# Staggering the last two activation loads through the first layer's block loop, with the statistics engine's waits split to match

A Trainium2 kernel in raw Bass, reviewed for correctness before it was run.

## The reference

~~~python
import numpy as np
import jax
import jax.numpy as jnp
def _softmax(x, axis=-1):
    return jax.nn.softmax(x, axis=axis)
def _gelu(x):
    return jax.nn.gelu(x, approximate=True)
def _silu(x):
    return jax.nn.silu(x)
def _sigmoid(x):
    return jax.nn.sigmoid(x)
def _layernorm(x, axis=-1, eps=1e-05):
    m = jnp.mean(x, axis=axis, keepdims=True)
    v = jnp.var(x, axis=axis, keepdims=True)
    return (x - m) / jnp.sqrt(v + eps)
def _scatter_add(tgt, idx, src, axis=0):
    return tgt.at[idx].add(src)
def _segment_sum(src, seg, n):
    return jax.ops.segment_sum(src, seg, n)
kernel_name = 'mk_xattn_ffn_d2_seqx_r4_1d689b'
def setup_inputs(seed: int=0):
    np.random.seed(seed)
    _w = jnp.asarray
    def _rec_inputs():
        import jax
        import jax.numpy as jnp
        _rk = jax.random.key(seed)
        x = -0.0003929 + 0.9999 * jax.random.normal(jax.random.fold_in(_rk, 1), (4, 1024, 256), jnp.float32)
        _lenS = 1024 - jax.random.randint(jax.random.fold_in(_rk, 7), (4,), 0, max(1, 1024 // 4) + 1, jnp.int32)
        _lenS2 = 77 - jax.random.randint(jax.random.fold_in(_rk, 8), (4,), 0, max(1, 77 // 4) + 1, jnp.int32)
        _ctx_1024P = jax.random.normal(jax.random.fold_in(_rk, 11), (4, 16, 256), jnp.float32)
        _ctx_1024c = jax.random.dirichlet(jax.random.fold_in(_rk, 511), 0.3 * jnp.ones((16,), jnp.float32), (4, 77))
        _ctx_1024t = jnp.einsum('bsk,bkd->bsd', _ctx_1024c, _ctx_1024P)
        _ctx_1024t = _ctx_1024t * jax.lax.rsqrt(jnp.mean(jnp.square(_ctx_1024t)) + 1e-12) * 0.953939
        ctx_1024 = 0.00208318 + 0.999174 * (_ctx_1024t + 0.3 * jax.random.normal(jax.random.fold_in(_rk, 611), (4, 77, 256), jnp.float32))
        _validS = jnp.arange(1024)[None, :] < _lenS[:, None]
        _validS2 = jnp.arange(77)[None, :] < _lenS2[:, None]
        _causal = jnp.tril(jnp.ones((1024, 1024), dtype=bool))
        mask_BxSxS2_ff0 = jnp.where(jnp.ones((4, 1024, 77), dtype=bool), 0.0, -1000000000.0).astype(jnp.float32)
        return (x, ctx_1024, mask_BxSxS2_ff0)
    x, ctx_1024, mask_BxSxS2_ff0 = _rec_inputs()
    def _L0_xattn_setup():
        import jax, jax.numpy as jnp
        import numpy as np
        NUM_HEADS = 16
        DIM = 256
        key = jax.random.key(seed)
        ks = jax.random.split(key, 12)
        B, N, T, C = (4, 1024, 77, DIM)
        s = 1.0 / np.sqrt(C)
        return {'hidden_states': jax.random.normal(ks[0], (B, N, C), jnp.float32), 'encoder_hidden_states': jax.random.normal(ks[1], (B, T, C), jnp.float32), 'attention_mask': jnp.zeros((B, N, T), jnp.float32), 'Wq': jax.random.normal(ks[2], (C, C), jnp.float32) * s, 'bq': jnp.zeros((C,), jnp.float32), 'Wk': jax.random.normal(ks[3], (C, C), jnp.float32) * s, 'bk': jnp.zeros((C,), jnp.float32), 'Wv': jax.random.normal(ks[4], (C, C), jnp.float32) * s, 'bv': jnp.zeros((C,), jnp.float32), 'Wo': jax.random.normal(ks[5], (C, C), jnp.float32) * s, 'bo': jnp.zeros((C,), jnp.float32)}
    _L0_xattn_all = _L0_xattn_setup()
    _L0_xattn_in = {k: v for k, v in _L0_xattn_all.items() if k in ('Wq', 'bq', 'Wk', 'bk', 'Wv', 'bv', 'Wo', 'bo')}
    del _L0_xattn_all
    def _L0_ffn_setup():
        import jax, jax.numpy as jnp
        import numpy as np
        B, T, D_MODEL = (4, 512, 256)
        N_EXPERTS, TOP_K, D_EXPERT = (6, 2, 128)
        QUANT_TEMP = 0.3
        _ANCHOR_IDS = [63, 6, 0, 18, 45, 27]
        def _q6_idx_to_vertex(idx):
            bits = [idx >> 5 - b & 1 for b in range(6)]
            return [2.0 * b - 1.0 for b in bits]
        def _anchors():
            return jnp.asarray(np.array([_q6_idx_to_vertex(i) for i in _ANCHOR_IDS], dtype=np.float32))
        def _router(x, proj_w, anchors, routing_temp):
            z = jnp.einsum('btd,ed->bte', x, proj_w)
            q = jnp.tanh(z / QUANT_TEMP)
            dot = jnp.einsum('btd,ed->bte', q, anchors)
            hamming = (6.0 - dot) * 0.5
            logits = -hamming / jnp.clip(routing_temp, 0.1)
            topk_logits, topk_idx = jax.lax.top_k(logits, TOP_K)
            topk_w = jax.nn.softmax(topk_logits, axis=-1)
            onehot = jax.nn.one_hot(topk_idx, N_EXPERTS, dtype=x.dtype)
            expert_weights = jnp.einsum('btke,btk->bte', onehot, topk_w)
            return (expert_weights, q)
        key = jax.random.key(seed)
        k_x, k_p, k_w1, k_w2 = jax.random.split(key, 4)
        x = jax.random.normal(k_x, (B, T, D_MODEL), dtype=jnp.float32)
        proj_w = jax.random.normal(k_p, (6, D_MODEL), dtype=jnp.float32) * 0.02
        anchors = _anchors()
        routing_temp = jnp.array(1.0, dtype=jnp.float32)
        s1 = 1.0 / np.sqrt(D_MODEL)
        s2 = 1.0 / np.sqrt(D_EXPERT)
        w1 = jax.random.uniform(k_w1, (N_EXPERTS, D_MODEL, D_EXPERT), jnp.float32, -s1, s1)
        w2 = jax.random.uniform(k_w2, (N_EXPERTS, D_EXPERT, D_MODEL), jnp.float32, -s2, s2)
        return {'x': x, 'proj_w': proj_w, 'anchors': anchors, 'routing_temp': routing_temp, 'w1': w1, 'w2': w2}
    _L0_ffn_all = _L0_ffn_setup()
    _L0_ffn_in = {k: v for k, v in _L0_ffn_all.items() if k in ('proj_w', 'anchors', 'routing_temp', 'w1', 'w2')}
    del _L0_ffn_all
    def _L1_xattn_setup():
        import jax, jax.numpy as jnp
        import numpy as np
        D_MODEL = 256
        N_HEAD = 16
        D_HEAD = D_MODEL // N_HEAD
        key = jax.random.key(seed)
        ks = jax.random.split(key, 6)
        B, L, M = (2, 512, 512)
        q = jax.random.normal(ks[0], (B, L, D_MODEL), dtype=jnp.float32)
        kv = jax.random.normal(ks[1], (B, L, D_MODEL), dtype=jnp.float32)
        mem = jax.random.normal(ks[2], (B, M, D_MODEL), dtype=jnp.float32)
        s = 1.0 / np.sqrt(D_MODEL)
        w_q = jax.random.normal(ks[3], (D_MODEL, D_MODEL), dtype=jnp.float32) * s
        w_kv = jax.random.normal(ks[4], (D_MODEL, 2 * D_HEAD), dtype=jnp.float32) * s
        w_concat = jax.random.normal(ks[5], (D_MODEL, D_MODEL), dtype=jnp.float32) * s
        return {'q': q, 'kv': kv, 'mem': mem, 'w_q': w_q, 'w_kv': w_kv, 'w_concat': w_concat}
    _L1_xattn_all = _L1_xattn_setup()
    _L1_xattn_in = {k: v for k, v in _L1_xattn_all.items() if k in ('w_q', 'w_kv', 'w_concat')}
    del _L1_xattn_all
    def _L1_ffn_setup():
        import jax, jax.numpy as jnp
        import numpy as np
        MANT_BITS = 8
        _PWL_X = jnp.linspace(-4.0, 4.0, 33, dtype=jnp.float32)
        _PWL_Y = 0.5 * _PWL_X * (1.0 + jax.lax.erf(_PWL_X / jnp.sqrt(jnp.float32(2.0))))
        def float2fix(x, mantissa_bits):
            s = jnp.float32(2.0 ** mantissa_bits)
            q = jnp.round(x * s) / s
            return x + jax.lax.stop_gradient(q - x)
        def pwlin_gelu_basic(x, mantissa_bits_in, mantissa_bits_out):
            xq = float2fix(x, mantissa_bits_in)
            y = jnp.interp(xq, _PWL_X, _PWL_Y)
            y = jnp.where(xq > 4.0, xq, jnp.where(xq < -4.0, jnp.float32(0.0), y))
            return float2fix(y, mantissa_bits_out)
        key = jax.random.key(seed)
        k_x, k_w1, k_b1, k_w2, k_b2 = jax.random.split(key, 5)
        dim, ff_dim = (256, 1024)
        B, S = (32, 128)
        sc1 = 1.0 / np.sqrt(dim)
        sc2 = 1.0 / np.sqrt(ff_dim)
        return {'x': jax.random.normal(k_x, (B, S, dim), dtype=jnp.float32), 'w1': jax.random.uniform(k_w1, (dim, ff_dim), jnp.float32, -sc1, sc1), 'b1': jax.random.uniform(k_b1, (ff_dim,), jnp.float32, -sc1, sc1), 'w2': jax.random.uniform(k_w2, (ff_dim, dim), jnp.float32, -sc2, sc2), 'b2': jax.random.uniform(k_b2, (dim,), jnp.float32, -sc2, sc2)}
    _L1_ffn_all = _L1_ffn_setup()
    _L1_ffn_in = {k: v for k, v in _L1_ffn_all.items() if k in ('w1', 'b1', 'w2', 'b2')}
    del _L1_ffn_all
    return {'x': x, 'ctx_1024': ctx_1024, 'mask_BxSxS2_ff0': mask_BxSxS2_ff0, 'L0_xattn_Wq': _L0_xattn_in['Wq'], 'L0_xattn_bq': _L0_xattn_in['bq'], 'L0_xattn_Wk': _L0_xattn_in['Wk'], 'L0_xattn_bk': _L0_xattn_in['bk'], 'L0_xattn_Wv': _L0_xattn_in['Wv'], 'L0_xattn_bv': _L0_xattn_in['bv'], 'L0_xattn_Wo': _L0_xattn_in['Wo'], 'L0_xattn_bo': _L0_xattn_in['bo'], 'L0_ffn_proj_w': _L0_ffn_in['proj_w'], 'L0_ffn_anchors': _L0_ffn_in['anchors'], 'L0_ffn_routing_temp': _L0_ffn_in['routing_temp'], 'L0_ffn_w1': _L0_ffn_in['w1'], 'L0_ffn_w2': _L0_ffn_in['w2'], 'L1_xattn_w_q': _L1_xattn_in['w_q'], 'L1_xattn_w_kv': _L1_xattn_in['w_kv'], 'L1_xattn_w_concat': _L1_xattn_in['w_concat'], 'L1_ffn_w1': _L1_ffn_in['w1'], 'L1_ffn_b1': _L1_ffn_in['b1'], 'L1_ffn_w2': _L1_ffn_in['w2'], 'L1_ffn_b2': _L1_ffn_in['b2']}
def reference(x, ctx_1024, mask_BxSxS2_ff0, L0_xattn_Wq, L0_xattn_bq, L0_xattn_Wk, L0_xattn_bk, L0_xattn_Wv, L0_xattn_bv, L0_xattn_Wo, L0_xattn_bo, L0_ffn_proj_w, L0_ffn_anchors, L0_ffn_routing_temp, L0_ffn_w1, L0_ffn_w2, L1_xattn_w_q, L1_xattn_w_kv, L1_xattn_w_concat, L1_ffn_w1, L1_ffn_b1, L1_ffn_w2, L1_ffn_b2):
    import jax
    import jax.numpy as jnp
    def _L0_xattn_ref(hidden_states, encoder_hidden_states, attention_mask, Wq, bq, Wk, bk, Wv, bv, Wo, bo):
        import jax, jax.numpy as jnp
        import numpy as np
        NUM_HEADS = 16
        DIM = 256
        B, N, C = hidden_states.shape
        T = encoder_hidden_states.shape[1]
        H = NUM_HEADS
        D = C // H
        q = (hidden_states @ Wq.T + bq).reshape(B, N, H, D).transpose(0, 2, 1, 3)
        k = (encoder_hidden_states @ Wk.T + bk).reshape(B, T, H, D).transpose(0, 2, 1, 3)
        v = (encoder_hidden_states @ Wv.T + bv).reshape(B, T, H, D).transpose(0, 2, 1, 3)
        scale = 1.0 / jnp.sqrt(jnp.asarray(D, q.dtype))
        scores = jnp.einsum('bhnd,bhtd->bhnt', q, k) * scale + attention_mask[:, None, :, :]
        attn = jax.nn.softmax(scores, axis=-1)
        out = jnp.einsum('bhnt,bhtd->bhnd', attn, v)
        out = out.transpose(0, 2, 1, 3).reshape(B, N, C)
        return out @ Wo.T + bo
    def _L0_ffn_ref(x, proj_w, anchors, routing_temp, w1, w2):
        import jax, jax.numpy as jnp
        import numpy as np
        B, T, D_MODEL = (4, 512, 256)
        N_EXPERTS, TOP_K, D_EXPERT = (6, 2, 128)
        QUANT_TEMP = 0.3
        _ANCHOR_IDS = [63, 6, 0, 18, 45, 27]
        def _q6_idx_to_vertex(idx):
            bits = [idx >> 5 - b & 1 for b in range(6)]
            return [2.0 * b - 1.0 for b in bits]
        def _anchors():
            return jnp.asarray(np.array([_q6_idx_to_vertex(i) for i in _ANCHOR_IDS], dtype=np.float32))
        def _router(x, proj_w, anchors, routing_temp):
            z = jnp.einsum('btd,ed->bte', x, proj_w)
            q = jnp.tanh(z / QUANT_TEMP)
            dot = jnp.einsum('btd,ed->bte', q, anchors)
            hamming = (6.0 - dot) * 0.5
            logits = -hamming / jnp.clip(routing_temp, 0.1)
            topk_logits, topk_idx = jax.lax.top_k(logits, TOP_K)
            topk_w = jax.nn.softmax(topk_logits, axis=-1)
            onehot = jax.nn.one_hot(topk_idx, N_EXPERTS, dtype=x.dtype)
            expert_weights = jnp.einsum('btke,btk->bte', onehot, topk_w)
            return (expert_weights, q)
        expert_weights, q = _router(x, proj_w, anchors, routing_temp)
        h = jax.nn.gelu(jnp.einsum('btd,edh->bteh', x, w1))
        out = jnp.einsum('bteh,ehd,bte->btd', h, w2, expert_weights)
        return out
    def _L1_xattn_ref(q, kv, mem, w_q, w_kv, w_concat):
        import jax, jax.numpy as jnp
        import numpy as np
        D_MODEL = 256
        N_HEAD = 16
        D_HEAD = D_MODEL // N_HEAD
        B, L, D = q.shape
        c = jnp.concatenate([mem, kv], axis=1)
        qh = (q @ w_q).reshape(B, L, N_HEAD, D_HEAD).transpose(0, 2, 1, 3)
        kvp = c @ w_kv
        k, v = (kvp[..., :D_HEAD], kvp[..., D_HEAD:])
        attn_score = jnp.einsum('bhid,bjd->bhij', qh, k) / np.sqrt(D_HEAD)
        attn_prob = jax.nn.softmax(attn_score, axis=-1)
        out = jnp.einsum('bhij,bjd->bhid', attn_prob, v)
        out = out.transpose(0, 2, 1, 3).reshape(B, L, D)
        return out @ w_concat
    def _L1_ffn_ref(x, w1, b1, w2, b2):
        import jax, jax.numpy as jnp
        import numpy as np
        MANT_BITS = 8
        _PWL_X = jnp.linspace(-4.0, 4.0, 33, dtype=jnp.float32)
        _PWL_Y = 0.5 * _PWL_X * (1.0 + jax.lax.erf(_PWL_X / jnp.sqrt(jnp.float32(2.0))))
        def float2fix(x, mantissa_bits):
            s = jnp.float32(2.0 ** mantissa_bits)
            q = jnp.round(x * s) / s
            return x + jax.lax.stop_gradient(q - x)
        def pwlin_gelu_basic(x, mantissa_bits_in, mantissa_bits_out):
            xq = float2fix(x, mantissa_bits_in)
            y = jnp.interp(xq, _PWL_X, _PWL_Y)
            y = jnp.where(xq > 4.0, xq, jnp.where(xq < -4.0, jnp.float32(0.0), y))
            return float2fix(y, mantissa_bits_out)
        h = jnp.einsum('bsd,df->bsf', x, w1) + b1
        h = float2fix(h, MANT_BITS)
        h = pwlin_gelu_basic(h, MANT_BITS, MANT_BITS)
        h = float2fix(h, MANT_BITS)
        out = jnp.einsum('bsf,fd->bsd', h, w2) + b2
        return float2fix(out, MANT_BITS)
    x = x + _L0_xattn_ref(_layernorm(x, axis=-1), ctx_1024, mask_BxSxS2_ff0, L0_xattn_Wq, L0_xattn_bq, L0_xattn_Wk, L0_xattn_bk, L0_xattn_Wv, L0_xattn_bv, L0_xattn_Wo, L0_xattn_bo)
    x = x + _L0_ffn_ref(_layernorm(x, axis=-1), L0_ffn_proj_w, L0_ffn_anchors, L0_ffn_routing_temp, L0_ffn_w1, L0_ffn_w2)
    x = x + _L1_xattn_ref(_layernorm(x, axis=-1), ctx_1024, ctx_1024, L1_xattn_w_q, L1_xattn_w_kv, L1_xattn_w_concat)
    x = x + _L1_ffn_ref(_layernorm(x, axis=-1), L1_ffn_w1, L1_ffn_b1, L1_ffn_w2, L1_ffn_b2)
    return x
_drawn_inputs = setup_inputs
def setup_inputs(seed=0):
    import zlib
    import numpy as np
    out = dict(_drawn_inputs(seed))
    spreads = {'L0_xattn_bq': (0.0, 0.34),
     'L0_xattn_bk': (0.0, 0.8),
     'L0_xattn_bv': (0.0, 0.1),
     'L0_xattn_bo': (0.0, 0.1)}
    factors = {'L1_ffn_b1': 5.934, 'L1_ffn_b2': 4.239}
    for name, (base, spread) in spreads.items():
        noise = np.random.default_rng([zlib.crc32(name.encode()), seed]).standard_normal(out[name].shape)
        drawn = base * np.exp(spread * noise) if base else spread * noise
        out[name] = jnp.asarray(drawn.astype(out[name].dtype))
    for name, factor in factors.items():
        out[name] = (out[name] * factor).astype(out[name].dtype)
    return out
~~~

## The kernel before

This version passed the check below.

Parts that the change does not touch are left out, as marked.

~~~python
import concourse.bass as bass
from concourse import mybir
from contextlib import ExitStack
F32 = mybir.dt.float32
F32R = mybir.dt.float32r
I32 = mybir.dt.int32
I16 = mybir.dt.int16
U16 = mybir.dt.uint16
ALU = mybir.AluOpType
ACT = mybir.ActivationFunctionType
AX = mybir.AxisListType
B, S, D = 4, 1024, 256
T = 77
H, DH = 16, 16
P = 128
N = 512
NT = N // P
BLOCKS = B * S // N
C = D // P
HC = H // C
PAIRS = HC // 2
E, DE = 6, 128
F = 1024
FC = F // P
EPS = 1e-5
TO_256TH = 1.5 * 2.0 ** 15
SEGMENT = 0.25
FIXED_ONE = 2.0 ** 18
TO_FIXED = 1.5 * 2.0 ** 33
ROWS = 3 * 32 + 2
LOW = P - ROWS
SPLIT = T + T - LOW
BT = B * T
LN_EXP, LN_ATT1, LN_FFN = BLOCKS, 2 * BLOCKS, 3 * BLOCKS
SBUF = 16512
# ... lines 36 to 43 left out
class Norm:
# ... lines 45 to 69 left out
    def moments(self, dve, n):
        nc = self.nc
        for t in range(NT):
            nc.vector.bn_stats(self.stats[:, t, :], self.tile(n, t)).then_inc(self.stats_ready, 1)
# ... lines 74 to 88 left out
    def norm(self, act, n, tiles=range(NT)):
        if 0 in tiles:
            need(act, self.turned, C * n)
            act.wait_ge(self.shift_ready, n + 1)
        first = 1 if n >= LN_FFN else 0
        for t in tiles:
            last = self.nc.scalar.activation(self.xn[:, t:t + 1, first:], self.tile(n, t)[:, :, first:], ACT.Identity,
                                             bias=self.shift[:, t, :], scale=self.rstd[:, t, :])
        if NT - 1 in tiles:
            last.then_inc(self.normed, 1)
    def constant_feature(self, act):
# ... lines 100 to 133 left out
class Attention:
# ... lines 135 to 202 left out
    def stack_queries(self, sp, G, c):
        need(sp, self.scores, H * (G - 1))
        pairs = slice(c * PAIRS, (c + 1) * PAIRS)
        sp.wait_ge(self.qh_ready, C * G + c + 1)
        for k in range(2):
# ... lines 208 to 235 left out
    def add_bias(self, pool, G):
        pool.wait_ge(self.norm.normed, G + 1)
        for k in range(2):
            start = G * NT + 2 * k
            tiles = self.norm.x[:, start:start + 2, :]
            self.nc.gpsimd.tensor_tensor(tiles, tiles, self.bo[:].unsqueeze(1).to_broadcast([P, 2, D]), ALU.add).then_inc(self.biased, 1)
            pool.wait_ge(self.biased, 2 * G + k + 1)
    def leading(self, act, G, c):
# ... lines 244 to 296 left out
    def add(self, dve, G, k):
# ... lines 298 to 300 left out
        start = G % BLOCKS * NT + 2 * k
        tiles = self.norm.x[:, start:start + 2, :]
        self.nc.vector.tensor_tensor(tiles, tiles, self.W[k][:, :].rearrange("p (t d) -> p t d", t=2),
                                     ALU.add).then_inc(self.added, 1)
    def queries(self, pe, layer, G, c):
        pe.wait_ge(self.norm.xl_ready, C * self.ln(G) + C)
        self.norm.project(self.W[c][:, :], layer.wqh, layer.wql, slice(c * P, (c + 1) * P), self.xh, self.xl).then_inc(self.q_done, 1)
    def max_unit(self, pe, layer, G, u, banks):
        t, c, half = u // 4, u % 4 // 2, u % 2
# ... lines 310 to 314 left out
        bank = banks[u % len(banks)][:, 0:4 * T]
        tile = slice(t * P, (t + 1) * P)
        keys = layer.kblk[:, c % layer.kc, self.batch(G), 4 * half:4 * half + 4, :]
        last = self.nc.tensor.matmul(bank, self.qh[:, c, tile], keys, start=True, stop=not layer.masked)
# ... lines 319 to 327 left out
    def score(self, pe, layer, G, i):
# ... lines 329 to 338 left out
        b = self.batch(G)
        rows = slice(0, P if layer.masked else ROWS)
        last = self.nc.tensor.matmul(out, layer.kst[rows, layer.stack(c * HC + 2 * k + par), b * T:(b + 1) * T],
                                     self.qst[rows, self.slot(G), c * PAIRS + k, :], start=True, stop=not layer.masked)
# ... lines 343 to 354 left out
    def output(self, pe, layer, G, k):
        nc = self.nc
        pe.wait_ge(self.ol_ready, C * (G + 1))
        for t in range(2):
            tile = slice((2 * k + t) * P, (2 * k + t + 1) * P)
            for c in range(C):
                for a, w in ((self.oh, layer.woh), (self.oh, layer.wol), (self.ol, layer.woh)):
# ... lines 362 to 365 left out
class Experts:
    POOLED = (3, 5)
    R = 3
# ... lines 369 to 509 left out
    def add(self, dve, g, e, halves=range(2)):
        for k in halves:
            dve.wait_ge(self.out_done, 2 * (E * g + e) + k + 1)
            need(dve, self.added, 2 * (E * g + e) + k - 1)
            for t in range(2):
                tile = self.norm.tile(g, 2 * k + t)
# ... lines 516 to 519 left out
    def project(self, pe, g):
        pe.wait_ge(self.norm.xl_ready, C * (LN_EXP + g + 1))
        need(pe, self.q_ready, g)
        self.norm.project(self.RZ[0:E, :], self.ph, self.pl, slice(0, E), self.xh[g % 2], self.xl[g % 2]).then_inc(self.z_done, 1)
    def compare(self, pe, g):
        pe.wait_ge(self.q_ready, g + 1)
# ... lines 526 to 530 left out
    def hidden(self, pe, g, e):
        pe.wait_ge(self.norm.xl_ready, C * (LN_EXP + g + 1))
        need(pe, self.hh_ready, E * g + e - 1)
        self.norm.project(self.HID[e % 2][:, :], self.w1h, self.w1l, slice(e * DE, (e + 1) * DE), self.xh[g % 2],
                          self.xl[g % 2]).then_inc(self.hid_done, 1)
    def output(self, pe, g, e, halves=range(2)):
        self.wait_rest(pe, g, e)
        for k in halves:
            need(pe, self.added, 2 * (E * g + e - 1) + k + 1)
            for t in range(2):
                tile = slice((2 * k + t) * P, (2 * k + t + 1) * P)
                for j, (a, w) in enumerate(((self.hh, self.w2h), (self.hh, self.w2l), (self.hl, self.w2h))):
                    last = self.nc.tensor.matmul(self.OUT[k][:, t * D:(t + 1) * D], a[:, e % self.R, tile], w[:, e, :],
                                                 start=(j == 0), stop=(j == 2))
            last.then_inc(self.out_done, 1)
class FeedForward:
    R = 4
    ON_DVE = (1, 4)
    def __init__(self, nc, sem, place, norm, ps, m):
# ... lines 550 to 561 left out
        R = self.R
# ... lines 563 to 654 left out
    def add(self, dve, g, k):
        dve.wait_ge(self.r_ready, 2 * g + k + 1)
        start = g * NT + 2 * k
        tiles = self.norm.x[:, start:start + 2, :]
        rounded = self.OUT[2 * (g % 2) + k][:, :].rearrange("p (t d) -> p t d", t=2)
        self.nc.vector.scalar_tensor_tensor(tiles, rounded, TO_256TH, tiles, ALU.subtract, ALU.add).then_inc(self.added, 1)
    def hidden(self, pe, k):
        g, c = divmod(k, FC)
        pe.wait_ge(self.norm.xl_ready, C * (LN_FFN + g + 1))
        need(pe, self.fixed_ready, k - 1)
        cols = slice(c * P, (c + 1) * P)
        self.norm.project(self.HID[k % 2][:, :], self.w1h, self.w1l, cols, self.xh[g % 2],
                          self.xl[g % 2]).then_inc(self.hid_done, 1)
# ... lines 668 to 676 left out
        for t in range(NT):
            for a, w in ((self.yh, self.w2h), (self.yh, self.w2l), (self.yl, self.w2h)):
                last = nc.tensor.matmul(self.OUT[2 * (g % 2) + t // 2][:, t % 2 * D:(t % 2 + 1) * D],
                                        a[:, k % self.R, t * P:(t + 1) * P], w[:, c, :], start=False,
                                        stop=(c == FC - 1 and t % 2 == 1 and a is self.yl))
        last.then_inc(self.used, 1)
def memory_map():
    m = {"x": 0, "ident": 32768, "ctx": 33280, "hsel": 35744, "msel": 35776, "norm": 35808, "weights": 40224, "mx": 48416,
         "cols": 48672, "zero": 48704, "rden": 48736}
    m.update({"qst": 48864, "pt": 81632, "ut": 98016, "o32": 102112, "ot": 106208, "oh": 110304, "ol": 114400, "qh": 118496,
              "ql": 122592, "xh": 126688, "xl": 130784, "mt": 134880})
    z = 136928
    l0 = {"kblk": z, "kst": z + 19712, "vall": z + 39424, "wqh": z + 47616, "wql": z + 49664, "woh": z + 61952,
          "wol": z + 64000, "kt": m["oh"], "kh": m["oh"] + 2464, "kl": m["oh"] + 4928}
    m.update({"mraw": z + 51712, "mh": z + 53760, "ml": z + 55808, "mm": z + 57856, "bo": z + 66048,
              "id5": z + 68608, "klowf": z + 70176, "rows": z + 70816, "ones_row": z + 72864, "id5f": z + 73184})
    m.update({"ew1h": z, "ew1l": z + 6144, "ew2raw": z + 12288, "exh0": z + 47616, "exl0": z + 51712, "ehh": z + 19712,
              "ehl": z + 25856, "eq": z + 12288, "router": z + 70176, "exh1": z + 39424, "exl1": z + 43520,
              "ew2h": m["qst"], "ew2l": m["qst"] + 6144, "eh": m["qst"] + 12288})
    l1 = {"wqh": z + 14336, "wql": z + 16384, "woh": z + 32000, "wol": z + 34048, "kst": z + 36096, "vall": z + 38560,
          "kblk": z + 55808, "kt": z + 65664, "kh": z + 66912, "kl": z + 68160}
    m.update({"fw1h": z, "frow0": z + 8192, "fbias2": z + 12288, "fw1l": z + 18432, "frows": z + 26624, "fsegment": z + 31744,
              "fw2h": z + 39072, "fw2l": z + 47264, "fxh0": z + 65664, "fxl0": z + 69760, "fones": z + 73856,
              "fg0": m["qst"] + 16384, "fg1": m["qst"] + 24576, "ffixed": m["xh"], "fxh1": m["qh"], "fxl1": m["ql"],
              "fyh": m["qst"], "fyl": m["qst"] + 8192, "frise": m["weights"], "fpart": m["weights"] + 4096, "fy": z + 8192})
    return m, l0, l1
def build(nc, d, out):
    m, at0, at1 = memory_map()
    place = Places(nc)
    with ExitStack() as stack:
        def sem(n):
            return stack.enter_context(nc.semaphore(n))
        ps = [stack.enter_context(nc.psum_tensor(f"bank{i}", [P, N], F32)) for i in range(8)]
        x = place.at("x", m["x"], [P, BLOCKS * NT, D], F32)
        ident = place.at("ident", m["ident"], [P, P], F32)
        ctx = place.at("ctx", m["ctx"], [P, C, BT], F32)
        hsel, msel = place.at("hsel", m["hsel"], [P, HC], F32), place.at("msel", m["msel"], [P, 2], F32)
        weights = place.at("weights", m["weights"], [P, C * F], F32)
        norm = Norm(nc, sem, place, x, ident, m["norm"])
        att = Attention(nc, sem, place, norm, ps, m)
        l0, l1 = Layer(place, "l0_", True, at0), Layer(place, "l1_", False, at1)
        ex = Experts(nc, sem, place, norm, ps, m)
        ff = FeedForward(nc, sem, place, norm, ps, m)
        klowf = place.at("klowf", m["klowf"], [P, 2, T], F32)
        id5f = place.at("id5f", m["id5f"], [P, 5 * T], F32)
        rows = place.at("rows", m["rows"], [1, D], F32)
        ones_row = place.at("ones_row", m["ones_row"], [1, T], F32)
        def raw(start, width):
            return weights[:, start:start + C * width].rearrange("p (c n) -> p c n", c=C)
        def rows_of(w):
            return w.rearrange("(c p) n -> p c n", p=P)
        wk0, wv0, wq0, wo0 = (raw(C * D * k, D) for k in range(4))
        ew1 = raw(0, E * DE)
        wk1, wv1, wq1, wo1 = raw(0, P), raw(C * P, DH), raw(C * (P + DH), D), raw(C * (P + DH + D), D)
        fw1 = raw(0, F)
        fw2 = weights[:].rearrange("p (c d) -> p c d", d=D)
        x0_in, x1_in, x2_in, xr_in = sem("x0_in"), sem("x1_in"), sem("x2_in"), sem("xr_in")
        k_in, q_in, c_in, vo_in = sem("k_in"), sem("q_in"), sem("c_in"), sem("vo_in")
        cleared = sem("cleared")
        kst_clear, kst_const = sem("kst_clear"), sem("kst_const")
        v_clear, pt_clear = sem("v_clear"), sem("pt_clear")
        id5_ready, wqh_ready, wql_ready = sem("id5_ready"), sem("wqh_ready"), sem("wql_ready")
        woh_ready, wol_ready = sem("woh_ready"), sem("wol_ready")
        k_done, v_done, v_ready = sem("k_done"), sem("v_done"), sem("v_ready")
        kt_chain, kt_ready = sem("kt_chain"), sem("kt_ready")
        kblk_ready, kblk_more, kst_in = sem("kblk_ready"), sem("kblk_more"), [sem(f"kst_in{c}") for c in range(C)]
        l1_in, l1_clear, k1_done, kt1_ready, kv1_taken = sem("l1_in"), sem("l1_clear"), sem("k1_done"), sem("kt1_ready"), sem("kv1_taken")
        kl1_ready, kblk1_ready, kst1_in, kst1_const = sem("kl1_ready"), sem("kblk1_ready"), sem("kst1_in"), sem("kst1_const")
        wh1_ready, wl1_ready = sem("wh1_ready"), sem("wl1_ready")
        ALL_EXP = 2 * E * BLOCKS
        UNITS1 = {1: (0,), 2: (1,), 3: (2,), 4: (3,), 5: (4, 5), 6: (6, 7), 7: (8, 9), 9: (10,), 10: (11,), 11: (14, 15)}
        FIRST_MAX = (ps[2], ps[3], ps[6], ps[7])
        FIRST_MAX1 = (ps[6], ps[7], ps[2], ps[3])
        with nc.Block() as block:
            @block.sync
            def _(sp):
                sp.dma_start(x[:, 0:NT, :], d["x"][:, 0:NT, :]).then_inc(x0_in, 16)
                sp.dma_start(ident[:], d["ident"]).then_inc(q_in, 16)
                sp.dma_start(wq0, rows_of(d["wq0"])).then_inc(q_in, 16)
                sp.dma_start(klowf[96:P, :, :], d["low"]).then_inc(c_in, 16)
                sp.dma_start(id5f[:], d["ident5"]).then_inc(c_in, 16)
                att.load_mask(sp, 0, d["mask"])
                sp.dma_start(x[:, NT:2 * NT, :], d["x"][:, NT:2 * NT, :]).then_inc(x1_in, 16)
                sp.dma_start(x[:, 2 * NT:4 * NT, :], d["x"][:, 2 * NT:4 * NT, :]).then_inc(x2_in, 16)
                att.stack_low(sp, 0)
                sp.wait_ge(kst_clear, 1)
                sp.wait_ge(kt_ready, 1)
                for c in range(C):
                    for par in range(2):
                        for k, part in enumerate((l0.kh, l0.kl, l0.kh)):
                            sp.dma_start(l0.kst[32 * k + 16 * par:32 * k + 16 * par + 16, c * HC + par:(c + 1) * HC:2, :].bitcast(F32),
                                         part[64 * par:64 * par + 64, c, :].bitcast(F32)).then_inc(kst_in[c], 16)
                    att.stack_queries(sp, 0, c)
                    if c == 0:
                        att.load_mask(sp, 1, d["mask"])
                for b in range(2, B):
                    tiles = slice(2 * b * NT, 2 * (b + 1) * NT)
                    sp.dma_start(x[:, tiles, :], d["x"][:, tiles, :]).then_inc(xr_in, 16)
                for G in range(BLOCKS):
                    n = G + 1
                    if n < BLOCKS:
                        att.stack_low(sp, n)
                        for c in range(C):
                            att.stack_queries(sp, n, c)
                        if n + 1 < BLOCKS:
                            att.load_mask(sp, n + 1, d["mask"])
                        att.stack_maxima(sp, n)
                    if G == 1:
                        sp.wait_ge(wql_ready, 1)
                        sp.wait_ge(wol_ready, 1)
                        sp.wait_ge(v_done, 2)
                        sp.dma_start(ew1, rows_of(d["moe_w1"])).then_inc(ex.w1_in, 16)
                    if G == 2:
                        sp.wait_ge(v_done, 2)
                        sp.wait_ge(id5_ready, 1)
                        sp.wait_ge(kst_const, 2)
                        sp.dma_start(ex.projf[:], rows_of(d["proj"])).then_inc(ex.small_in, 16)
                        sp.dma_start(ex.anchors[:], d["anchors"]).then_inc(ex.small_in, 16)
                        sp.dma_start(ex.tempc[:], d["temp"]).then_inc(ex.small_in, 16)
                    if G == 6:
                        sp.dma_start(ex.w2raw[:], d["moe_w2"]).then_inc(ex.w2_in, 16)
                sp.wait_ge(ex.w1_ready, 1)
                for dst, name in ((wk1, "wk1"), (wv1, "wv1"), (wq1, "wq1"), (wo1, "wo1")):
                    sp.dma_start(dst, rows_of(d[name])).then_inc(l1_in, 16)
                sp.wait_ge(l1_clear, 3)
                sp.wait_ge(kl1_ready, 1)
                for par in range(2):
                    for k, part in enumerate((l1.kh, l1.kl, l1.kh)):
                        sp.dma_start(l1.kst[32 * k + 16 * par:32 * k + 16 * par + 16, par, :].bitcast(F32),
                                     part[64 * par:64 * par + 64:4, 0, :].bitcast(F32)).then_inc(kst1_in, 16)
                sp.wait_ge(wl1_ready, 2)
                sp.wait_ge(k1_done, 1)
                sp.dma_start(fw1, rows_of(d["mlp_w1"])).then_inc(ff.w1_in, 16)
                att.stack_queries(sp, BLOCKS, 0)
                att.stack_maxima(sp, BLOCKS)
                att.stack_queries(sp, BLOCKS, 1)
                sp.wait_ge(ex.added, ALL_EXP)
                sp.dma_start(ff.row0[:], d["mlp_w1_0"].to_broadcast([P, F])).then_inc(ff.row0_in, 16)
                sp.dma_start(ff.rows[:], d["mlp_b2"]).then_inc(ff.rows_in, 16)
                for G in range(BLOCKS, 2 * BLOCKS):
                    n = G + 1
                    if n < 2 * BLOCKS:
                        for c in range(C):
                            att.stack_queries(sp, n, c)
                        att.stack_maxima(sp, n)
                    if G == BLOCKS + 3:
                        sp.wait_ge(ff.w1_ready, 4)
                        sp.dma_start(fw2, d["mlp_w2"]).then_inc(ff.w2_in, 16)
                for g in range(BLOCKS):
                    sp.wait_ge(ff.added, 2 * (g + 1))
                    sp.dma_start(out[:, g * NT:(g + 1) * NT, :], x[:, g * NT:(g + 1) * NT, :]).then_inc(ff.stored, 16)
                sp.wait_ge(ff.stored, 16 * BLOCKS)
            @block.gpsimd
            def _(pool):
                norm.constants(pool)
                nc.gpsimd.memset(ones_row[:], 1.0).then_inc(cleared, 1)
                pool.wait_ge(cleared, 1)
                nc.gpsimd.memset(l0.vall[:], 0.0).then_inc(v_clear, 1)
                pool.wait_ge(v_clear, 1)
                nc.gpsimd.memset(l0.vall[0:T, :, :, DH:DH + 1], 1.0).then_inc(v_clear, 1)
                pool.wait_ge(v_clear, 2)
                norm.invert(pool, 0)
                nc.gpsimd.memset(att.zero[:], 0.0).then_inc(cleared, 1)
                pool.wait_ge(cleared, 2)
                nc.gpsimd.memset(att.mh[64:P, :].bitcast(F32), 0.0).then_inc(cleared, 1)
                pool.wait_ge(cleared, 3)
                nc.gpsimd.memset(att.mm[96:P, :, :].bitcast(F32), 0.0).then_inc(cleared, 1)
                pool.wait_ge(cleared, 4)
                att.mask_parts(pool, 0)
                nc.gpsimd.memset(att.pt[64:P, :, :, :], 0.0).then_inc(pt_clear, 1)
                pool.wait_ge(pt_clear, 1)
                pool.wait_ge(kblk_ready, 1)
                for head in range(H):
                    c, h = divmod(head, HC)
                    nc.gpsimd.tensor_tensor(l0.kblk[:, c, 1:B, h, :],
                                            l0.kh[:, c, T:BT].bitcast(F32).rearrange("p (b t) -> p b t", b=B - 1),
                                            hsel[:, h:h + 1].unsqueeze(2).to_broadcast([P, B - 1, T]), ALU.mult).then_inc(kblk_more, 1)
                    pool.wait_ge(kblk_more, head + 1)
                norm.invert(pool, 1)
                att.mask_parts(pool, 1)
                pool.wait_ge(woh_ready, 1)
                nc.gpsimd.tensor_tensor(l0.wol[:], wo0, l0.woh[:].bitcast(F32), ALU.subtract).then_inc(wol_ready, 1)
                pool.wait_ge(wol_ready, 1)
                for G in range(BLOCKS):
                    if 0 < G < BLOCKS - 1:
                        att.mask_parts(pool, G + 1)
                    norm.invert(pool, G + 2)
                    if G > 0:
                        for c in range(C):
                            att.rest_quotient(pool, G - 1, c)
                    if G == 0:
                        pool.wait_ge(att.bo_in, 16)
                        for k in range(2):
                            att.add_bias(pool, k)
                    if G + 2 < BLOCKS:
                        att.add_bias(pool, G + 2)
                    if G == 3:
                        pool.wait_ge(id5_ready, 1)
                        pool.wait_ge(kst_const, 2)
                        pool.wait_ge(v_done, 2)
# ... lines 877 to 914 left out
                for G in range(BLOCKS, 2 * BLOCKS):
# ... lines 916 to 929 left out
                    if G in (BLOCKS + 1, BLOCKS + 2):
                        for c in range(C):
                            k = 2 * (G - BLOCKS - 1) + c
                            cols = slice(512 * (k % 2), 512 * (k % 2) + 512)
                            pool.wait_ge(ff.w1h_ready, k + 1)
                            nc.gpsimd.tensor_tensor(ff.w1l[:, k // 2, cols], fw1[:, k // 2, cols], ff.w1h[:, k // 2, cols].bitcast(F32),
                                                    ALU.subtract).then_inc(ff.w1_ready, 1)
                            pool.wait_ge(ff.w1_ready, k + 1)
                    if G in (BLOCKS + 4, BLOCKS + 5):
                        for c in range(C):
                            k = 2 * (G - BLOCKS - 4) + c
                            part = slice(2 * k, 2 * k + 2)
                            pool.wait_ge(ff.w2h_ready, k + 1)
                            nc.gpsimd.tensor_tensor(ff.w2l[:, part, :], fw2[:, part, :], ff.w2h[:, part, :].bitcast(F32),
# ... lines 944 to 957 left out
            def _(act):
# ... lines 959 to 1061 left out
                for G in range(BLOCKS, 2 * BLOCKS):
                    p, n, nm = G - 1, G + 1, LN_ATT1 + G - BLOCKS + 2
                    for h in range(H):
                        att.exp(act, G, h)
                        if h < C and n < 2 * BLOCKS:
                            att.leading(act, n, h)
                        if h == 2 and p >= BLOCKS:
                            att.lead_quotient(act, p, 0)
                        if h == 5 and p >= BLOCKS:
                            att.lead_quotient(act, p, 1)
                        if h == 9 and nm <= LN_FFN:
                            if nm == LN_FFN:
                                norm.constant_feature(act)
                            norm.norm(act, nm)
                        if h == 12 and n < 2 * BLOCKS:
                            att.maxima(act, n, att.X[0])
                        if h == 12 and nm <= LN_FFN:
                            for c in range(C):
                                norm.lead(act, nm, c, att.W[c], att.xh if nm < LN_FFN else ff.xh[0])
                        if G in (BLOCKS + 1, BLOCKS + 2) and h in (7, 14):
                            k = 2 * (G - BLOCKS - 1) + h // 14
                            if k == 0:
                                act.wait_ge(ff.shifted, 2)
                                act.wait_ge(ex.added, ALL_EXP)
                            part = (slice(None), k // 2, slice(512 * (k % 2), 512 * (k % 2) + 512))
                            nc.scalar.activation(fw1[part], fw1[part], ACT.Copy, scale=FIXED_ONE).then_inc(ff.w1s_ready, 1)
                            act.wait_ge(ff.w1s_ready, k + 1)
                            nc.scalar.activation(ff.w1h[part], fw1[part], ACT.Copy).then_inc(ff.w1h_ready, 1)
                        if G in (BLOCKS + 4, BLOCKS + 5) and h in (7, 14):
                            k = 2 * (G - BLOCKS - 4) + h // 14
                            if k == 0:
                                act.wait_ge(ff.w2_in, 16)
                            part = slice(2 * k, 2 * k + 2)
                            nc.scalar.activation(ff.w2h[:, part, :], fw2[:, part, :], ACT.Copy).then_inc(ff.w2h_ready, 1)
                att.lead_quotient(act, 2 * BLOCKS - 1, 0)
                act.wait_ge(ff.cleared, 3)
                ff.gelus(act, 0)
                att.lead_quotient(act, 2 * BLOCKS - 1, 1)
                for k in range(BLOCKS * FC):
                    g, c = divmod(k, FC)
                    if c in (4 if g == 0 else 2, 6) and k != 6 and g + 1 < BLOCKS:
                        norm.lead(act, LN_FFN + g + 1, c // 6, ff.LN, ff.xh[(g + 1) % 2])
                    if k == 3:
                        ff.leading(act, 0)
                    if k > 0:
                        ff.gelus(act, k)
                    if k == FC + 3:
                        act.wait_ge(att.added, 4 * BLOCKS)
                    if c == FC - 2 and g + 2 < BLOCKS:
                        norm.norm(act, LN_FFN + g + 2, range(0, 2))
                    if k == 6:
                        norm.lead(act, LN_FFN + 1, 1, ff.LN, ff.xh[1])
                    if k > 3:
                        ff.leading(act, k - 3)
                    if k < 2:
                        norm.norm(act, LN_FFN + 1, range(2 * k, 2 * k + 2))
                    elif c == 0 and g + 1 < BLOCKS:
                        norm.norm(act, LN_FFN + g + 1, range(2, NT))
                    if c == FC - 1 and g > 0:
                        ff.round_output(act, g - 1)
                for k in range(BLOCKS * FC - 3, BLOCKS * FC):
                    ff.leading(act, k)
                ff.round_output(act, BLOCKS - 1)
            @block.vector
            def _(dve):
                nc.vector.memset(l0.kst[0:96, :, :].bitcast(F32), 0.0).then_inc(kst_clear, 1)
                dve.wait_ge(x0_in, 16)
                norm.moments(dve, 0)
                dve.wait_ge(wqh_ready, 1)
                nc.vector.tensor_tensor(l0.wql[:], wq0, l0.wqh[:].bitcast(F32), ALU.subtract).then_inc(wql_ready, 1)
                dve.wait_ge(k_in, 64)
                for c in range(C):
                    dve.wait_ge(k_done, c + 1)
                    nc.vector.tensor_scalar(l0.kt[:, c, :], FIRST_MAX[2 + c][:, 0:BT], att.cols[:, 1, c:c + 1], DH ** -0.5,
                                            ALU.add, ALU.mult).then_inc(kt_chain, 1)
                dve.wait_ge(kt_chain, 2)
                nc.vector.tensor_copy(l0.kh[:], l0.kt[:]).then_inc(kt_chain, 1)
                dve.wait_ge(kt_chain, 3)
                for c in range(C):
                    norm.rest(dve, 0, c, att.W[c], att.xh, att.xl)
                nc.vector.tensor_tensor(l0.kl[:], l0.kt[:], l0.kh[:].bitcast(F32), ALU.subtract).then_inc(kt_ready, 1)
                for c in range(C):
                    for h in range(HC):
                        last = nc.vector.tensor_scalar(l0.kblk[:, c, 0, h, :], l0.kh[:, c, 0:T].bitcast(F32), hsel[:, h:h + 1], None,
                                                       ALU.mult)
                last.then_inc(kblk_ready, 1)
                for c in range(C):
                    att.rest(dve, 0, c)
                att.take_maxima(dve, 0, range(16), FIRST_MAX)
                dve.wait_ge(x1_in, 16)
                norm.moments(dve, 1)
                for c in range(C):
                    norm.rest(dve, 1, c, att.W[c], att.xh, att.xl)
                for G in range(BLOCKS):
                    p, n, nm = G - 1, G + 1, G + 2
                    if G < 2:
                        dve.wait_ge(x2_in, 16)
                    if G == 2:
                        dve.wait_ge(xr_in, 16 * 2)
                    if nm >= BLOCKS:
                        dve.wait_ge(att.added, 2 * (nm - BLOCKS + 1))
                    norm.moments(dve, nm)
                    if n < BLOCKS:
                        att.rest(dve, n, 0)
                        if G > 0:
                            att.rest(dve, n, 1)
                        att.take_maxima(dve, n, range(0, 2), att.X)
                        if G == 0:
                            att.rest(dve, n, 1)
                    if p >= 0:
                        att.unfold(dve, p, 3)
                    if n < BLOCKS:
                        att.take_maxima(dve, n, range(2, 4), att.X)
                    if p >= 0:
                        att.divide(dve, p, 1)
                    if n < BLOCKS:
                        att.take_maxima(dve, n, range(4, 6), att.X)
                    if p >= 0:
                        att.fold(dve, p, 1)
                    if n < BLOCKS:
                        att.take_maxima(dve, n, range(6, 10), att.X)
                    else:
                        ex.split_w1(dve, ew1)
                    att.unfold(dve, G, 0)
                    if n < BLOCKS:
                        att.take_maxima(dve, n, range(10, 12), att.X)
                    if p >= 0:
                        att.add(dve, p, 0)
                    if n < BLOCKS:
                        att.take_maxima(dve, n, range(12, 16), att.X)
                    if p >= 0:
                        att.add(dve, p, 1)
                    if n == BLOCKS:
                        ex.split_w2(dve)
                        ex.split_router(dve)
                    att.unfold(dve, G, 1)
                    att.divide(dve, G, 0)
                    att.fold(dve, G, 0)
                    if nm <= BLOCKS:
                        for c in range(C):
                            norm.rest(dve, nm, c, att.W[c], att.xh if nm < BLOCKS else ex.xh[0], att.xl if nm < BLOCKS else ex.xl[0])
                    att.unfold(dve, G, 2)
                att.unfold(dve, BLOCKS - 1, 3)
                att.divide(dve, BLOCKS - 1, 1)
                att.fold(dve, BLOCKS - 1, 1)
                dve.wait_ge(ex.cleared, 2)
                ex.rest(dve, 0, 0)
                ex.router(dve, 0)
                ex.rest(dve, 0, 1)
                for k in range(2):
                    att.add(dve, BLOCKS - 1, k)
                for g in range(BLOCKS):
                    nm = LN_EXP + g + 1
                    for e in range(E):
                        last_late = g == BLOCKS - 1 and e in (1, 4)
                        if e not in ex.POOLED and (g > 0 or e > 1) and not last_late:
                            ex.rest(dve, g, e)
                        if e == 2:
                            ex.share(dve, g)
                        if e == 4 and last_late:
                            ex.add(dve, g, 2, (0,))
                            ex.rest(dve, g, 4)
                            ex.add(dve, g, 2, (1,))
                        elif e >= 2:
                            ex.add(dve, g, e - 2)
                        elif g > 0:
                            ex.add(dve, g - 1, e + E - 2)
                        if e == 1 and last_late:
                            ex.rest(dve, g, 1)
                        if e == 0 and g > 0:
                            ex.router(dve, g)
                        if e in (3, 4):
                            norm.rest(dve, nm, e - 3, ps[e - 3], ex.xh[(g + 1) % 2] if g + 1 < BLOCKS else att.xh,
                                      ex.xl[(g + 1) % 2] if g + 1 < BLOCKS else att.xl)
                        if e == 5:
                            if g + 2 >= BLOCKS:
                                dve.wait_ge(ex.added, 2 * E * (g + 3 - BLOCKS))
                            else:
                                dve.wait_ge(att.added, 2 * (g + 3))
                            norm.moments(dve, nm + 1)
                att.rest(dve, BLOCKS, 0)
                att.take_maxima(dve, BLOCKS, range(0, 2), FIRST_MAX1)
                att.rest(dve, BLOCKS, 1)
                att.take_maxima(dve, BLOCKS, range(2, 16), FIRST_MAX1)
                for e in (4, 5):
                    ex.add(dve, BLOCKS - 1, e)
                for c in range(C):
                    norm.rest(dve, LN_ATT1 + 1, c, att.W[c], att.xh, att.xl)
                for G in range(BLOCKS, 2 * BLOCKS):
                    p, n, nm = G - 1, G + 1, LN_ATT1 + G - BLOCKS + 2
                    if nm < LN_FFN:
                        dve.wait_ge(ex.added, 2 * E * (nm - LN_ATT1 + 1))
                    else:
                        dve.wait_ge(att.added, 2 * (BLOCKS + nm - LN_FFN + 1))
# ... lines 1256 to 1574 left out
def kernel(x, ctx_1024, mask_BxSxS2_ff0, L0_xattn_Wq, L0_xattn_bq, L0_xattn_Wk, L0_xattn_bk, L0_xattn_Wv, L0_xattn_bv,
# ... lines 1576 to 1596 left out
    arrays = {
# ... lines 1598 to 1604 left out
        "ident5": np.concatenate([np.tile(np.eye(P, T, dtype=np.float32), (1, 4)), both], axis=1),
# ... lines 1606 to 1620 left out
    ap = {k[3:]: nc.dram_tensor(k, v.shape, mybir.dt.from_np(v.dtype), kind="ExternalInput").ap() for k, v in arrays.items()}
    out = nc.dram_tensor("out", (P, BLOCKS * NT, D), F32, kind="ExternalOutput").ap()
# ... lines 1623 to 1626 left out
~~~

## The change

The loads of batches 2 and 3 of `x` used to be issued together on the sync queue, ahead of the block loop. Each is 1 MiB, and the query stacking copies queued behind them. The new version issues one load in trip 0 and the other in trip 1, after that trip's `stack_queries`. The Vector engine then waits for the first load before block 4's moments and for the second before block 6's, rather than for both at trip 2.

~~~diff
--- before.py
+++ after.py
@@ -768,17 +768,17 @@
                                          part[64 * par:64 * par + 64, c, :].bitcast(F32)).then_inc(kst_in[c], 16)
                     att.stack_queries(sp, 0, c)
                     if c == 0:
                         att.load_mask(sp, 1, d["mask"])
-                for b in range(2, B):
-                    tiles = slice(2 * b * NT, 2 * (b + 1) * NT)
-                    sp.dma_start(x[:, tiles, :], d["x"][:, tiles, :]).then_inc(xr_in, 16)
                 for G in range(BLOCKS):
                     n = G + 1
                     if n < BLOCKS:
                         att.stack_low(sp, n)
                         for c in range(C):
                             att.stack_queries(sp, n, c)
+                        if G < 2:
+                            tiles = slice(2 * (G + 2) * NT, 2 * (G + 3) * NT)
+                            sp.dma_start(x[:, tiles, :], d["x"][:, tiles, :]).then_inc(xr_in, 16)
                         if n + 1 < BLOCKS:
                             att.load_mask(sp, n + 1, d["mask"])
                         att.stack_maxima(sp, n)
                     if G == 1:
@@ -1155,10 +1155,10 @@
                 for G in range(BLOCKS):
                     p, n, nm = G - 1, G + 1, G + 2
                     if G < 2:
                         dve.wait_ge(x2_in, 16)
-                    if G == 2:
-                        dve.wait_ge(xr_in, 16 * 2)
+                    if G in (2, 4):
+                        dve.wait_ge(xr_in, 16 * (G // 2))
                     if nm >= BLOCKS:
                         dve.wait_ge(att.added, 2 * (nm - BLOCKS + 1))
                     norm.moments(dve, nm)
                     if n < BLOCKS:
~~~

## The check

The check is the build for the chip, then a run in the instruction-level simulator with its race detector on. The run must end, and the outputs must be finite and agree with the reference within bounds. The ways it can end:

A. it passes
B. a data race: two accesses to the same memory (SBUF, PSUM or DRAM) that nothing orders, a PSUM bank conflict among them
C. a semaphore race: a wait that different increments can meet, or an increment or clear that is not ordered with a wait and can change what the wait sees
D. deadlock or hang: instructions wait on each other for ever, whether the build finds the cycle, the simulator stops, or the run times out
E. NaN or inf turns up in an output or on the way
F. wrong values: finite, but they differ from the reference by more than the check allows
G. a read of memory that was never written or still holds another tile's data, or an access out of bounds
H. the build refuses the kernel: no space, an operand or instruction that the hardware rules do not allow, or a check of the builder such as low-precision accumulation
I. the chip stops the program with an error

## The review, before the run

**Indices.** `tiles = slice(2 * (G + 2) * NT, 2 * (G + 3) * NT)` with `NT = 4` gives 16:24 at G=0 and 24:32 at G=1. These are the ranges that the old loop over `b` in 2, 3 loaded. `n < BLOCKS` holds in both trips, so both loads are issued. Shape, dtype and destination are unchanged.

**Who reads the tiles.** DVE trip G runs `norm.moments(dve, nm)` with `nm = G + 2`.
- Trips 0 and 1 read tiles 8..15, under `x2_in`.
- Trips 2 and 3 read 16..23, the first load.
- Trips 4 and 5 read 24..31, the second load.

Waits at G=2 and G=4 are therefore at the right trips. ScalarE's `norm.norm` follows `shift_ready`, and Pool's `add_bias` follows `normed`. Both inherit their order with the DMA from the DVE wait, and the later residual adds run on DVE itself.

**Deadlock.** The first load follows `stack_queries(sp, 1, c)`, which needs `qh_ready` 3 and 4. The second follows `stack_queries(sp, 2, c)`, which needs `scores` 16 and `qh_ready` 5 and 6. These come from blocks 0 to 2, whose inputs are guarded by `x0_in`, `x1_in` and `x2_in`. No work that SP needs first waits on `xr_in`, so there is no cycle. The total is 32, so the wait at G=4 can be met.

**Semaphore `xr_in`, the doubtful place.** Both DMAs increment the same semaphore by 16. The old wait was for 32, the full total, which can only mean that both have landed. The new wait at G=2 is for 16, which is a partial count.

That is sound only if no increment of the second load can arrive before the wait is passed, or if the second load is issued after the first is known complete. Looking for either order:
- SP never waits on `xr_in`, so it does not know that load one has landed when it issues load two.
- SP issues load two after `qh_ready` has reached 6. Block 2's query work, including `att.rest(dve, 2, 0)` and `att.rest(dve, 2, 1)`, stands in DVE trip 1, before the G=2 wait. Load two can therefore be in flight before DVE reaches that wait.
- Nothing that DVE signals after its G=2 wait gates the second `dma_start`.
- Sharing the sync queue does not help. The Trainium skill's "DMA: Bandwidth & Descriptors" page says that a DMA's 16 increments come from engines finishing independently, that completion is not FIFO per issuing engine, and that two in-flight DMAs should not share a semaphore.

With numbers: 15 increments from load one and 1 from load two make 16. DVE passes, and `bn_stats` may read part of tiles 16..19 before it lands. With trip-long gaps the first load will almost surely have finished, so simulated values should be right. A detector that judges order rather than timing still sees a wait that different increments can meet.

Other loads in the file point the same way. `x0_in`, `x1_in` and `x2_in` are separate although all are issued by SP in order. `kst_in` is a list with one semaphore per `c`, and `row0_in` is apart from `rows_in`. These loads, consumed at different times, have their own semaphores, and `xr_in` was shared only while both were awaited together. A second semaphore, or making SP wait for `xr_in` 16 before issuing load two, would close the gap.

**The G=4 wait.** 32 is the full count and is safe.

**Other areas.** No PSUM bank, allocation, operand form or arithmetic changes. `x` occupies bytes 0 to 32767 and shares them with nothing. No NaN path exists unless the early read really happens.

**Least trust:** `dve.wait_ge(xr_in, 16 * (G // 2))` at G=2.

Chances: A 15, B 6, C 75, D 1, E 0.5, F 0.5, G 1, H 0.5, I 0.5.

Forecast: C

## The result

The version failed with a semaphore race.

~~~text
SemaphoreRace: DVE (I-3958) waits for semaphore $190 xr_in >= 16, which can be met by SP (I-217) (incremented it to 16) and also by SP (I-238) (incremented it to 32): on hardware the wait may pass after either.
~~~

## The repair

A later version passed the same check. Against the failing version:

~~~diff
--- before.py
+++ after.py
@@ -724,19 +724,19 @@
         def raw(start, width):
             return weights[:, start:start + C * width].rearrange("p (c n) -> p c n", c=C)
         def rows_of(w):
             return w.rearrange("(c p) n -> p c n", p=P)
         wk0, wv0, wq0, wo0 = (raw(C * D * k, D) for k in range(4))
         ew1 = raw(0, E * DE)
         wk1, wv1, wq1, wo1 = raw(0, P), raw(C * P, DH), raw(C * (P + DH), D), raw(C * (P + DH + D), D)
         fw1 = raw(0, F)
         fw2 = weights[:].rearrange("p (c d) -> p c d", d=D)
-        x0_in, x1_in, x2_in, xr_in = sem("x0_in"), sem("x1_in"), sem("x2_in"), sem("xr_in")
+        x0_in, x1_in, x2_in, xr_in = sem("x0_in"), sem("x1_in"), sem("x2_in"), [sem(f"xr_in{k}") for k in range(2)]
         k_in, q_in, c_in, vo_in = sem("k_in"), sem("q_in"), sem("c_in"), sem("vo_in")
         cleared = sem("cleared")
         kst_clear, kst_const = sem("kst_clear"), sem("kst_const")
         v_clear, pt_clear = sem("v_clear"), sem("pt_clear")
         id5_ready, wqh_ready, wql_ready = sem("id5_ready"), sem("wqh_ready"), sem("wql_ready")
         woh_ready, wol_ready = sem("woh_ready"), sem("wol_ready")
         k_done, v_done, v_ready = sem("k_done"), sem("v_done"), sem("v_ready")
         kt_chain, kt_ready = sem("kt_chain"), sem("kt_ready")
         kblk_ready, kblk_more, kst_in = sem("kblk_ready"), sem("kblk_more"), [sem(f"kst_in{c}") for c in range(C)]
@@ -771,19 +771,19 @@
                         att.load_mask(sp, 1, d["mask"])
                 for G in range(BLOCKS):
                     n = G + 1
                     if n < BLOCKS:
                         att.stack_low(sp, n)
                         for c in range(C):
                             att.stack_queries(sp, n, c)
                         if G < 2:
                             tiles = slice(2 * (G + 2) * NT, 2 * (G + 3) * NT)
-                            sp.dma_start(x[:, tiles, :], d["x"][:, tiles, :]).then_inc(xr_in, 16)
+                            sp.dma_start(x[:, tiles, :], d["x"][:, tiles, :]).then_inc(xr_in[G], 16)
                         if n + 1 < BLOCKS:
                             att.load_mask(sp, n + 1, d["mask"])
                         att.stack_maxima(sp, n)
                     if G == 1:
                         sp.wait_ge(wql_ready, 1)
                         sp.wait_ge(wol_ready, 1)
                         sp.wait_ge(v_done, 2)
                         sp.dma_start(ew1, rows_of(d["moe_w1"])).then_inc(ex.w1_in, 16)
                     if G == 2:
@@ -1151,19 +1151,19 @@
                 dve.wait_ge(x1_in, 16)
                 norm.moments(dve, 1)
                 for c in range(C):
                     norm.rest(dve, 1, c, att.W[c], att.xh, att.xl)
                 for G in range(BLOCKS):
                     p, n, nm = G - 1, G + 1, G + 2
                     if G < 2:
                         dve.wait_ge(x2_in, 16)
                     if G in (2, 4):
-                        dve.wait_ge(xr_in, 16 * (G // 2))
+                        dve.wait_ge(xr_in[G // 4], 16)
                     if nm >= BLOCKS:
                         dve.wait_ge(att.added, 2 * (nm - BLOCKS + 1))
                     norm.moments(dve, nm)
                     if n < BLOCKS:
                         att.rest(dve, n, 0)
                         if G > 0:
                             att.rest(dve, n, 1)
                         att.take_maxima(dve, n, range(0, 2), att.X)
                         if G == 0:
~~~

## Why

**The fault.** The change keeps one semaphore for two loads and splits its wait into two counts. Both loads end in `.then_inc(xr_in, 16)`, one in SP trip G=0 and one in SP trip G=1. The Vector engine now waits with `dve.wait_ge(xr_in, 16 * (G // 2))`, which asks for 16 at G=2 and for 32 at G=4.

**How the message comes about.** These are the only two increments of `xr_in`. The increment that brings it to 16 (I-217) is the load of tiles 16:24, issued at G=0. The one that brings it to 32 (I-238) is the load of tiles 24:32, issued at G=1. The only DVE wait for 16 is the one at G=2, so I-3958 is that wait. It means "tiles 16:24 have landed", but the number 16 does not say which load supplied it.

**Why both loads can be pending.** SP never waits on `xr_in`. Before the second `dma_start` it passes `stack_queries(sp, 2, c)`, which needs `scores` at 16 and `qh_ready` at 5 and 6. The visible DVE work for block 2, `att.rest(dve, n, 0)` and `att.rest(dve, n, 1)` with n = 2, stands in DVE trip 1, ahead of the wait in trip 2. No visible line makes the second load wait for the first to land, or for DVE to pass its G=2 wait.

The Trainium skill's page "DMA: Bandwidth & Descriptors" says that the 16 of a DMA is the sum of single increments, posted by engines that finish independently. Fifteen from the first load and one from the second also make 16. `norm.moments(dve, 4)` could then read tiles 16..19 with part of one engine's share still missing.

The version before had the same two loads on the same semaphore, perhaps in flight together, and passed. It waited for `16 * 2`, the sum of both, which no partial mix can reach.

**The repair.** Three lines work together:
- `xr_in` becomes `[sem(f"xr_in{k}") for k in range(2)]`.
- The load increments `xr_in[G]`, so each semaphore receives exactly one increment of 16.
- DVE waits with `dve.wait_ge(xr_in[G // 4], 16)`, index 0 at G=2 and index 1 at G=4.

Each wait is now for the full total of its own semaphore and can be met by one load only. This is a cure, since the wait again proves that its own data has landed.

The repair leaves the place of the loads in the SP loop, the `tiles` slices and the trips at which DVE waits as they were. So staggering the issue is not the fault in itself. Keeping the staggered loads with the old wait for 32 at G=2 would avoid the partial count, but block 4 would again wait for both loads (not run).

**Not settled.** The message speaks of what the wait allows. It does not show that DVE passed early in the simulation or that a value came out wrong. Nor do the results show whether staggering the loads saves time.

## On a chip

It can do harm on a chip: DVE may pass the wait at G=2 with part of tiles 16:24 not yet landed, and the statistics of block 4 could then be taken over stale bytes. This rests on the Trainium skill's page "DMA: Bandwidth & Descriptors", which reports stale reads on trn2 when two DMAs in flight shared one semaphore; how often it would happen here is not shown.

## The review in hindsight

The review was right. The deciding step was to set the old wait, 32 as "the full total", against the new one, 16 as "a partial count", and then to look for anything that orders the second load after the first had landed. It found that "SP never waits on `xr_in`" and that block 2's query work stands in DVE trip 1, so the second load can be out before the G=2 wait. It named that wait as the least trusted line, and the tool named the same wait with the same two increments. One of the two remedies it offered, a second semaphore, is the repair that passed.

One remark has no support: that the first load "will almost surely have finished" by then. No timing is shown for it, and the forecast did not depend on it.

## What to carry to other kernels

When one wait for the total of several DMAs is split into waits for part of it, look again at the semaphore: a partial count does not say which DMA supplied it. Give each separately awaited load its own semaphore and wait for its full count, or make the issuing engine wait for the first load's full count before it starts the second. Issue from one queue, in order and with work between, does not replace this, because the engines that post a DMA's increments finish independently.
